# A change to a kernel

A Trainium2 kernel in raw Bass. Each change is traced through the code before it is run; then its result is given, and at the end why.

## The kernel

This version passes the check below. Parts that the changes do not touch are left out, as marked.

~~~python
from contextlib import ExitStack
import numpy as np
import concourse.bass as bass
from concourse import mybir
F32 = mybir.dt.float32
BF16 = mybir.dt.bfloat16
I32 = mybir.dt.int32
ALU = mybir.AluOpType
ACT = mybir.ActivationFunctionType
AX = mybir.AxisListType
NB = 16
T = 128
D = 256
TOK = NB * T
# ... lines 15 to 18 left out
        self.eng, self.fn, self.waits, self.signals, self.value, self.end = eng, fn, waits, False, 0, 0
# ... lines 20 to 30 left out
class Prog:
# ... lines 32 to 39 left out
        self.free, self.step = dict.fromkeys(self.ENGS, 0), 0
    def add(self, eng, fn, waits, cost=200):
        ws = list(flat(waits)) + self.pending[eng]
        self.pending[eng] = []
        for w in ws:
            if isinstance(w, Op):
                w.signals = True
        op = Op(eng, fn, ws)
        self.q[eng].append(op)
        op.end = self.free[eng] = cost + max(
            [self.free[eng]] + [self.LATENCY[w.eng] + w.end for w in ws
                                if isinstance(w, Op) and (w.eng, eng) != ("tensor", "tensor")])
        self.step = max(self.step, op.end)
        return op
# ... lines 54 to 56 left out
    def dma(self, group, out, in_, *waits, eng="sync"):
        group.n += 16
        sem = group.sem
        self.add(eng, lambda e: e.dma_start(out, in_).then_inc(sem, 16), waits).dma = True
        return group
    def stage_end(self):
        last = [self.q[e][-1] for e in ("tensor", "scalar", "vector", "gpsimd") if self.q[e]]
# ... lines 64 to 69 left out
    def mm(self, out, lhsT, rhs, start, stop, *waits, **kw):
        cost = self.per(rhs, 0.42 if rhs.dtype == BF16 else 1.68, 4)
        return self.add("tensor", lambda e: e.matmul(out, lhsT, rhs, start=start, stop=stop, **kw), waits, cost)
    def tr(self, out, in_, ident, *waits):
        return self.add("tensor", lambda e: e.transpose(out, in_, ident), waits, 161)
    def act(self, out, in_, func, *waits, **kw):
        return self.add("scalar", lambda e: e.activation(out, in_, func, **kw), waits, self.per(out, 0.75, 150))
    def elementwise(self, eng, fn, out, waits):
        return self.add(eng, fn, waits, self.per(out, {"vector": 1.05, "scalar": 0.75, "gpsimd": 2.3}[eng]))
    def tt(self, eng, out, a, b, op, *waits):
        return self.elementwise(eng, lambda e: e.tensor_tensor(out, a, b, op), out, waits)
    def ts(self, eng, out, in_, s1, s2, op0, op1, *waits):
        if s2 is None:
            return self.elementwise(eng, lambda e: e.tensor_scalar(out, in_, s1, None, op0), out, waits)
        return self.elementwise(eng, lambda e: e.tensor_scalar(out, in_, s1, s2, op0, op1), out, waits)
# ... lines 85 to 87 left out
    def cp(self, eng, out, in_, *waits):
        if eng == "scalar":
            return self.elementwise(eng, lambda e: e.copy(out, in_), out, waits)
        return self.elementwise(eng, lambda e: e.tensor_copy(out, in_), out, waits)
    def red(self, out, in_, op, *waits, **kw):
        return self.elementwise("vector", lambda e: e.tensor_reduce(out, in_, AX.X, op, **kw), in_, waits)
# ... lines 94 to 133 left out
    def done(self, n, *ops):
        self.readers[n] = list(flat(ops))
        self.open[n] = False
def interleave(k, units, width, apart=0):
    units, live, slots = list(units)[::-1], [], list(range(width))
    start = k.free["tensor"]
    while units or live:
        while units and slots:
            live.append([start, units.pop()(slots[0]), slots.pop(0)])
            start += apart
        u = min(live, key=lambda u: u[0])
        k.step = 0
        op = next(u[1], live)
        if op is live:
            live.remove(u)
            slots.append(u[2])
            continue
        u[0] = op.end if op else k.step or 1 + max(v[0] for v in live)
def split3(k, hi, mid, lo, x, r, tmp, *waits):
    o = k.cp("vector", hi, x, *waits)
# ... lines 154 to 158 left out
class Core:
    BASE = 16512
    def __init__(self, nc, ctx, ins):
        self.nc, self.ins = nc, ins
        k = self.k = Prog(nc, ctx)
        self.names, self.rb, self.used = 0, None, {}
        self.low = self.BASE
        self.X = self.at("X", [128, NB, D], F32)
        self.xT = self.at("xT", [128, 2, TOK], F32)
        self.ident = self.at("ident", [128, 128], F32)
# ... lines 169 to 173 left out
        self.R = self.at("R", [128, 4, D], F32)
        self.st = self.at("st", [128, 4, 12], F32)
# ... lines 176 to 178 left out
        self.ps = ctx.enter_context(nc.psum_tensor("ps", [128, 8, 512], F32))
# ... lines 180 to 195 left out
    def at(self, name, shape, dt, off=None):
        size = int(np.prod(shape[1:])) * (2 if dt == BF16 else 4)
        size = -(-size // 32) * 32
        if off is None:
            off = self.low
            self.low += size
        self.names += 1
        assert off + size <= 229360, (name, off + size)
        return self.nc.alloc_sbuf_tensor_at(f"{name}_{self.names}", list(shape), dt, offset=off)
# ... lines 205 to 207 left out
        self.rb = Ring(list(ids))
        self.rb.readers = [self.used.get(b, []) for b in self.rb.bufs]
    def bank(self):
        n, b, free = self.rb.take()
        return n, self.ps[:, b, :], free
    def accumulate(self, tag, total, lhs, w, *waits):
        n = self.count.get(tag, 0)
        self.count[tag] = n + 1
        for j in range(4):
            t = self.k.mm(self.ps[:, j // 2, 256 * (j % 2):256 * (j % 2) + 256], lhs(j), w,
                          n == 0 and j % 2 == 0, n == total - 1 and j % 2 == 1, *waits,
                          self.accfree if n == 0 else None, skip_group_check=True)
        return t, n == total - 1
# ... lines 221 to 226 left out
        n, p, free = self.bank()
# ... lines 228 to 234 left out
    def rsqrt(self, x, eps, w, *waits, scale=None):
        k = self.k
        y, v, a = w
        if scale is None:
            o = k.ts("vector", v, x, eps, None, ALU.add, None, *waits)
        else:
            o = k.ts("vector", v, x, scale, eps, ALU.mult, ALU.add, *waits)
        o = k.ts("vector", y.bitcast(I32), v.bitcast(I32), 1, None, ALU.logical_shift_right, None, o)
        o = k.ts("vector", y.bitcast(I32), y.bitcast(I32), -1.0, 1597463007.0, ALU.mult, ALU.add, o)
        for _ in range(3):
            o = k.stt(a, y, -0.5, y, ALU.mult, ALU.mult, o)
            o = k.tt("vector", a, a, v, ALU.mult, o)
            o = k.stt(y, a, 1.5, y, ALU.add, ALU.mult, o)
        return o
    def finish(self, g, residual, last=False):
        k = self.k
        R, st, w = self.R, self.st, self.rsq
# ... lines 252 to 269 left out
def bc(ap, n, inner=False):
    if inner:
        return ap.unsqueeze(2).broadcast_to([ap.shape[0], ap.shape[1], n])
    return ap.unsqueeze(1).broadcast_to([ap.shape[0], n, ap.shape[1]])
def g4(ap):
    return ap.rearrange("p (b t) -> p b t", b=4)
def conv(k, acc, p, w, bias, free, *waits):
    o = k.act(acc, p, ACT.Identity, free, *waits, scale=w[:, 3:4], bias=bias)
# ... lines 278 to 283 left out
    k, ins = c.k, c.ins
# ... lines 285 to 316 left out
        F = lambda name, *shape: c.at(f"d{name}{i}", [128, *shape], F32)
# ... lines 318 to 325 left out
    F = lambda name: [b[name] for b in bufs]
    KQ, acc, V, E = F("KQ"), F("acc"), F("V"), F("E")
    NT, RT, Tm, TT, Z = F("NT"), F("RT"), F("T"), F("TT"), F("Z")
    O, G, st, sw = F("O"), F("G"), F("st"), F("sw")
# ... lines 330 to 340 left out
        cols = slice(512 * g, 512 * g + 512)
        n, p, free = c.bank()
# ... lines 343 to 368 left out
    end = [pre] * SLOTS
    def unit(s, g, h):
        cols = slice(512 * g, 512 * g + 512)
# ... lines 372 to 384 left out
        bn, p, free = c.bank()
# ... lines 386 to 392 left out
        bn, p, t = project(3)
# ... lines 394 to 405 left out
        bn, p, t = project(2)
# ... lines 407 to 411 left out
        bn, p, free = c.bank()
# ... lines 413 to 434 left out
        bn, p, free = c.bank()
# ... lines 436 to 464 left out
        bn, p, free = c.bank()
# ... lines 466 to 471 left out
        bn, p, free = c.bank()
# ... lines 473 to 489 left out
        bn, p, free = c.bank()
# ... lines 491 to 497 left out
        end[s], last = c.accumulate(g, 16, lambda j: G[s][:, 128 * j:128 * j + 128], w["wo"][:, h, :], o, w["l2"])
# ... lines 499 to 503 left out
    interleave(c.k, (lambda s, g=g, h=h: unit(s, g, h) for g in range(4) for h in range(16)), SLOTS, APART)
# ... lines 505 to 510 left out
def project_cols(c, out, w, g, free, *waits):
    k = c.k
    for j in range(2):
        o = k.mm(out, w[:, j, :], c.xT[:, j, 512 * g:512 * g + 512], j == 0, j == 1, free,
                 c.xtready[4 * g:4 * g + 4], *waits)
    return o
def transpose4(c, eng, out, src, o, *waits):
    k = c.k
    bn, p, free = c.bank()
    for j in range(4):
        t = k.tr(p[:, 128 * j:128 * j + 128], src(j), c.ident[:, :], o, free)
    e = k.cp(eng, out, p, t, *waits)
    c.rb.done(bn, e)
    return e
def load_self(c):
    k, ins = c.k, c.ins
# ... lines 527 to 533 left out
def self_attention(c, w):
    k = c.k
    SL = 2
    QK = [c.at("aQK", [128, 2, 2, 512], F32) for _ in range(SL)]
    V = [c.at("aV", [128, 4, D], F32) for _ in range(SL)]
    S = [c.at("aS", [128, 4, T], F32) for _ in range(SL)]
    P = [c.at("aP", [128, 4, T], F32) for _ in range(SL)]
    PT = [c.at("aPT", [128, 512], F32) for _ in range(SL)]
    m = [c.at("am", [128, 12], F32) for _ in range(SL)]
    c.banks(range(8))
    end = [None] * SL
    def unit(s, g):
        st = end[s]
# ... lines 547 to 561 left out
        bn, p, free = c.bank()
# ... lines 563 to 574 left out
        pt = transpose4(c, "scalar", PT[s][:, :], lambda j: P[s][:, j, :], e, st)
# ... lines 576 to 588 left out
        for bn, _ in held:
            c.rb.done(bn, f)
        end[s] = [f, t]
    interleave(c.k, (lambda s, g=g: unit(s, g) for g in range(4)), SL)
def load_spline(c):
    k, ins = c.k, c.ins
# ... lines 595 to 601 left out
def spline(c, w):
# ... lines 603 to 605 left out
    XN, W, PR = (c.at(n, [128, 4, D], F32) for n in ("sXN", "sW", "sPR"))
# ... lines 607 to 611 left out
    cs, oc = (c.at(n, [128, 4, 8], F32) for n in ("scs", "soc"))
    m = c.at("sm", [128, 32], F32)
    st, sw = c.at("sst", [128, 4, 8], F32), c.at("ssw", [128, 12], F32)
    c.banks(range(8))
    V = "vector"
# ... lines 617 to 647 left out
        o2 = k.tt(V, PR[:, :, :].rearrange("p b (t j) -> p (b t) j", j=4),
                  XN[:, :, :].rearrange("p b (t j) -> p (b t) j", j=4),
                  bc(oh[:, bs, :].rearrange("p b t -> p (b t)"), 4, True), ALU.mult, o)
        o2 = k.red(xs[:, bs, :], PR[:, :, :].rearrange("p b (t j) -> p b j t", j=4), ALU.add, o2)
# ... lines 652 to 659 left out
    bn, p, free = c.bank()
# ... lines 661 to 675 left out
        bn, p, free = c.bank()
# ... lines 677 to 694 left out
        o1 = k.tt(V, v4(u), xs[:, bs, :], bc(mn, 4, True), ALU.subtract, gt)
# ... lines 696 to 712 left out
        def residual(b, R, free, o=o):
# ... lines 714 to 719 left out
def finish2(c, g, held, ready, release=True):
    f = c.finish(g, lambda b, R, free: c.k.tt("vector", R, rows2(c, held, g, b), c.X[:, b, :], ALU.add, ready, free))
    for bn, _ in held:
        c.rb.done(bn, f)
    return f
def transpose_rows(c, out, src, o, *waits):
# ... lines 726 to 728 left out
        bn, p, free = c.bank()
# ... lines 730 to 738 left out
    k, ins = c.k, c.ins
# ... lines 740 to 748 left out
def retention(c, w):
    k = c.k
    V_ = "vector"
    SL = 2
    F = lambda n, *s: [c.at("r" + n, [128, *s], F32) for _ in range(SL)]
    QE, KT, M1, M2 = F("QE", 2, 2, 512), F("KT", 2, 512), F("M1", 512), F("M2", 512)
    V, G, Rt = F("V", 4, D), F("G", 4, D), F("Rt", 16, T)
    Cn, Sq, GT = F("Cn", 4, D), F("Sq", 4, D), F("GT", 2, 512)
    m, sw = F("m", 128), F("sw", 192)
    c.banks(range(8))
    end = [None] * SL
    def unit(s, g):
        st = end[s]
        for n in range(2):
            for i in range(2):
                b1, p1, free = c.bank()
# ... lines 765 to 768 left out
                b2, p2, free = c.bank()
                t = project_cols(c, p2, w["w"][:, 2 * n + 1, :, 128 * i:128 * i + 128], g, free)
                a2 = k.tt(V_, g4(M2[s][:, :]), g4(p2), bc(w["xp"][:, 2 * n + 1, :], 4), ALU.mult, t)
# ... lines 772 to 792 left out
        for j in range(4):
# ... lines 794 to 805 left out
            for h in range(16):
                hs = slice(16 * h, 16 * h + 16)
# ... lines 808 to 836 left out
        end[s] = [finish2(c, g, held, t), t]
    interleave(c.k, (lambda s, g=g: unit(s, g) for g in range(4)), SL)
def qdq(c, x, s, waits, quant=None):
    k = c.k
    n = x.shape[1]
    V = "vector"
    am, sc, rc = s[:, 0:n], s[:, n:2 * n], s[:, 2 * n:3 * n]
    o = k.red(am, x, ALU.max, waits, apply_absolute_value=True)
    o = k.ts(V, sc, am, float(np.float32(1.0) / np.float32(127.0)), 1e-8, ALU.mult, ALU.max, o)
    o = k.add(V, lambda e: e.reciprocal(rc, sc), [o])
    last = None
    for j in range(n):
        q = k.ts(V, x[:, j, :], x[:, j, :], rc[:, j:j + 1], MAGIC, ALU.mult, ALU.add, o)
        last = q
    q = k.ts(V, x, x, MAGIC, 127.0, ALU.subtract, ALU.min, last)
    for j in range(n):
        last = k.ts(V, x[:, j, :], x[:, j, :], -127.0, sc[:, j:j + 1], ALU.max, ALU.mult, q)
    return last
def load_cross(c):
    k, ins = c.k, c.ins
# ... lines 857 to 868 left out
def cross_attention(c, w):
    k = c.k
    V_ = "vector"
    SL = 2
    F = lambda n, *s: [c.at("x" + n, [128, *s], F32) for _ in range(SL)]
# ... lines 874 to 876 left out
    QT, XT, KE, V = F("QT", 2, 512), F("XT", 2, 512), F("KE", 2, 2, 512), F("V", 4, D)
    XQ, P, PT, O = F("XQ", 4, D), F("P", 16, T), F("PT", 16 * T), F("O", 4, D)
# ... lines 879 to 886 left out
    end = [None] * SL
    def unit(s, g):
        st = end[s]
# ... lines 890 to 901 left out
        for i in range(2):
# ... lines 903 to 905 left out
            for r in range(2):
                ke = k.act(KE[s][:, i, r, :], p, ACT.Identity, t, st, b0, scale=w["par"][:, r:r + 1],
                           bias=bk[:, 2 * i + r:2 * i + r + 1])
# ... lines 909 to 920 left out
        pt = y = None
        for j in range(4):
            ts = slice(128 * j, 128 * j + 128)
            for r in range(4):
# ... lines 925 to 931 left out
                for h in range(4):
                    hh = 8 * (h // 2) + 2 * r + h % 2
                    n = 16 * j + hh
                    ex = k.act(P[s][:, hh, :], p[:, 128 * h:128 * h + 128], ACT.Exp, o, st, y, pt,
                               bias=mx[s][:, 0, n:n + 1], accum_out=mx[s][:, 1, n:n + 1])
                c.rb.done(bn, ex)
                yield
            hs = slice(16 * j, 16 * j + 16)
            r = k.add(V_, lambda e, hs=hs: e.reciprocal(mx[s][:, 2, hs], mx[s][:, 1, hs]), [ex, st])
            for q4 in range(4):
                pt = transpose4(c, V_ if q4 % 2 else "scalar", PT[s][:, 512 * q4:512 * q4 + 512],
# ... lines 943 to 968 left out
        end[s] = [finish2(c, g, held, t), t, y]
    interleave(c.k, (lambda s, g=g: unit(s, g) for g in range(4)), SL)
def load_gated(c):
    k, ins = c.k, c.ins
# ... lines 973 to 982 left out
def gated(c, w):
    k = c.k
    V_ = "vector"
    SL = 2
    G = [c.at("fG", [128, 512], F32) for _ in range(2)]
    H = [c.at("fH", [128, 6, 512], F32) for _ in range(SL)]
# ... lines 989 to 991 left out
    bsd = bc(w["sd"][:, :], 5)
    wd = k.ts("gpsimd", w["dn"][:, 0:5, :], w["dni"][:, 0:5, :], 128.0, None, ALU.subtract, None, w["l"])
    wd2 = k.ts("gpsimd", w["dn"][0:64, 5, :], w["dni"][0:64, 5, :], 128.0, None, ALU.subtract, None, w["l"])
    wd = k.tt("gpsimd", w["dn"][:, 0:5, :], w["dn"][:, 0:5, :], bsd, ALU.mult, wd, w["l"])
    wd = k.tt("gpsimd", w["dn"][0:64, 5, :], w["dn"][0:64, 5, :], w["sd"][0:64, :], ALU.mult, wd2)
    end = [None] * SL
    gfree = Ring(range(2))
    def unit(s, g):
        for n in range(6):
            M = 128 if n < 5 else 64
            cs = slice(128 * n, 128 * n + M)
            bn, p, free = c.bank()
            t = project_cols(c, p[0:M, :], w["gu"][:, 0, :, cs], g, free, wg)
            gi, _, gf = gfree.take()
            a = k.act(G[gi][0:M, :], p[0:M, :], ACT.Silu, t, gf, scale=w["s"][0:M, n:n + 1])
            c.rb.done(bn, a)
            bn, p, free = c.bank()
            t = project_cols(c, p[0:M, :], w["gu"][:, 1, :, cs], g, free)
            h = k.stt(H[s][0:M, n, :], p[0:M, :], w["s"][0:M, 6 + n:7 + n], G[gi][0:M, :], ALU.mult, ALU.mult,
                      t, a, end[s])
            c.rb.done(bn, h)
            gfree.done(gi, h)
            yield
        held = []
        for hh in range(2):
            bn, p, free = c.bank()
            for j in range(2):
                b = 2 * hh + j
                for n in range(6):
                    M = 128 if n < 5 else 64
                    t = k.mm(p[:, 256 * j:256 * j + 256], H[s][0:M, n, 128 * b:128 * b + 128], w["dn"][0:M, n, :],
                             n == 0, n == 5, h, wd, free)
            held.append((bn, p))
            yield
        end[s] = t
        finish2(c, g, held, t)
    interleave(c.k, (lambda s, g=g: unit(s, g) for g in range(4)), SL)
# ... lines 1029 to 1067 stand in the diff
            for j in range(2):
                t = project_rows(c, p[:, 256 * j:256 * j + 256], w["dn"][:, :, 0:256], 4 * g + 2 * h + j, 256, free, w["l"])
            pp.append((bn, p))
            for j in range(2):
# ... lines 1072 to 1174 stand in the diff
         "rp": c.at("hrp", [128, 2, 128], F32), "gm": c.at("hgm", [128, 1], F32), "l": k.loads()}
    k.dma(w["l"], w["par"][:, :], ins["c_par"])
    k.dma(w["l"], w["rp"][:, :, :], ins["c_rowpar"])
    k.dma(w["l"], w["gm"][:, :], ins["h_gamma"])
    k.dma(w["l"], w["ctx"][:, :, :], ins["ctx_2048"].rearrange("b t d -> t b d"))
    return w
def channels(c, w, gamma=False, last=False):
    k = c.k
    V_ = "vector"
    SL = 2
    F = lambda n, *s: [c.at("h" + n, [128, *s], F32) for _ in range(SL)]
    KE, VE, P, PT, m = F("KE", 2, D), F("VE", 2, 2, 128), F("P", 2, 8, D), F("PT", 2, 8, D), F("m", 3, 16)
    par4 = c.at("hpar4", [128, 2], F32)
    p4 = k.ts(V_, par4[:, :], w["par"][:, :], 0.25, None, ALU.mult, None, w["l"])
    c.banks(range(8))
    end = [None] * SL
    def unit(s, g):
        held = []
        for j in range(4):
            b = 4 * g + j
            st = end[s]
            for e in range(2):
                ke = k.act(KE[s][:, e, :], w["ctx"][:, b, :], ACT.Copy, w["l"], p4, st, scale=par4[:, e:e + 1])
            bn, p, free = c.bank()
            for nt in range(2):
                t = k.tr(p[:, 128 * nt:128 * nt + 128], w["ctx"][:, b, 128 * nt:128 * nt + 128], c.ident[:, :],
                         free, w["l"], c.c_ok)
            for e in range(2):
                ve = k.tt(V_, VE[s][:, :, e, :], p[:, 0:256].rearrange("p (n c) -> p n c", n=2), bc(w["rp"][:, e, :], 2),
# ... lines 1204 to 1206 left out
            for r in range(4):
                rs = slice(32 * r, 32 * r + 32)
                for mt in range(2):
                    bn, p, free = c.bank()
                    t = k.mm(p, c.X[rs, b, 128 * mt:128 * mt + 128], KE[s][rs, :, :].rearrange("p e n -> p (e n)"),
                             True, True, ke, free, c.xready[b])
                    i0 = 8 * mt + 2 * r
                    o = k.red(m[s][:, 0, i0:i0 + 2], p.rearrange("p (e n) -> p e n", e=2), ALU.max, t, st, negate=True)
                    for e in range(2):
                        ex = k.act(P[s][:, mt, 2 * r + e, :], p[:, 256 * e:256 * e + 256], ACT.Exp, o, st,
                                   bias=m[s][:, 0, i0 + e:i0 + e + 1], accum_out=m[s][:, 1, i0 + e:i0 + e + 1])
# ... lines 1218 to 1226 left out
                for nt in range(2):
# ... lines 1228 to 1232 left out
                    pt = k.cp("scalar" if nt else V_, PT[s][:, nt, 2 * r:2 * r + 2, :],
# ... lines 1234 to 1255 left out
    interleave(c.k, (lambda s, g=g: unit(s, g) for g in range(4)), SL)
# ... lines 1257 to 1259 left out
    k, ins = c.k, c.ins
# ... lines 1261 to 1266 left out
def ternary(c, w):
    k = c.k
    V_ = "vector"
    SL = 2
    F = lambda n, *s: [c.at("t" + n, [128, *s], F32) for _ in range(SL)]
    XN, st_, sw, m = F("XN", 4, D), F("st", 4, 8), F("sw", 12), F("m", 12)
    QB = [c.at("tQB", [128, 4, D], BF16) for _ in range(SL)]
    QT = [c.at("tQT", [128, 2, 512], BF16) for _ in range(SL)]
    G, PM, PT = F("G", 512), F("PM", 1024), F("PT", 8, 128)
# ... lines 1276 to 1279 left out
    end = [None] * SL
    def unit(s, g):
        st = end[s]
# ... lines 1283 to 1302 left out
        bn, p, free = c.bank()
# ... lines 1304 to 1312 left out
        pt = None
        for b in range(4):
            ts = slice(128 * b, 128 * b + 128)
            for h in range(2):
                hs = slice(512 * h, 512 * h + 512)
# ... lines 1318 to 1329 left out
            for h in range(2):
                pt = transpose4(c, V_ if h else "scalar", PT[s][:, 4 * h:4 * h + 4, :].rearrange("p n t -> p (n t)"),
# ... lines 1332 to 1343 left out
        end[s] = t
        finish2(c, g, held, t)
    interleave(c.k, (lambda s, g=g: unit(s, g) for g in range(4)), SL)
def load_quant(c):
    k, ins = c.k, c.ins
# ... lines 1349 to 1356 left out
def quant(c, w):
    k = c.k
    V_ = "vector"
    SL = 2
    F = lambda n, *s: [c.at("q" + n, [128, *s], F32) for _ in range(SL)]
# ... lines 1362 to 1369 left out
    for n, name in enumerate(("w1", "w2")):
        o = k.red(g1[:, n:n + 1], flat2[name], ALU.max, w["l"], apply_absolute_value=True)
        bn, p, free = c.bank()
# ... lines 1373 to 1375 left out
        bn, p, free = c.bank()
# ... lines 1377 to 1381 left out
        gs = k.ts(V_, g1[:, 8 + n:9 + n], g1[:, 4 + n:5 + n], 1.0 / 16129.0, None, ALU.mult, None, o)
# ... lines 1383 to 1385 left out
    end = [None] * SL
    def rowscale(am, sc, dq, n, o):
        o1 = k.add(V_, lambda e: e.reciprocal(sc, am), [o])
        o1 = k.ts(V_, sc, sc, 127.0, None, ALU.mult, None, o1)
        return o1, k.ts(V_, dq, am, g1[:, 8 + n:9 + n], None, ALU.mult, None, o1)
    def unit(s, g):
        st = end[s]
# ... lines 1393 to 1400 left out
        bn, p, free = c.bank()
# ... lines 1402 to 1410 left out
        for b in range(4):
            ts = slice(128 * b, 128 * b + 128)
            for h in range(2):
                hs = slice(512 * h, 512 * h + 512)
# ... lines 1415 to 1441 left out
        end[s] = t
# ... lines 1443 to 1446 left out
        for bn, _ in held:
            c.rb.done(bn, f)
    interleave(c.k, (lambda s, g=g: unit(s, g) for g in range(4)), SL)
def load_scan(c):
    k, ins = c.k, c.ins
# ... lines 1452 to 1463 left out
def scan(c, w):
    k = c.k
    V_ = "vector"
    SL = 4
    cb, dd, nw = (lambda i: w["s"][:, i:i + 1]), (lambda i: w["s"][:, 34 + i:35 + i]), (lambda i: w["s"][:, 66 + i:67 + i])
    hm = c.at("mhm", [128, TOK], BF16)
    lo = c.at("mlo", [64, TOK], BF16)
# ... lines 1471 to 1474 left out
    BC = c.at("mBC", [128, 2, 512], F32)
    CB = [c.at("mCB", [128, 4, T], F32) for _ in range(2)]
    SQ = [c.at("mSQ", [128, 512], F32) for _ in range(2)]
    sw = c.at("msw", [128, 16], F32)
    F = lambda n, *s: [c.at("m" + n, [128, *s], F32) for _ in range(SL)]
    acc, tn, Z = F("acc", 512), F("tn", 512), F("Z", 512)
    eoff = [c.low + 4096 * i for i in range(SL)]
    E = F("E", 2, 512)
    half = [c.at("mhalf", [64, 512], BF16, eoff[i] + 2048) for i in range(SL)]
    o = k.act(ah[:, 0:1], w["h"][:, 1:2], ACT.Exp, w["l"])
    a_ok = k.ts(V_, ah[:, 1:2], ah[:, 0:1], -1.0, None, ALU.mult, None, o)
# ... lines 1486 to 1492 left out
    end = [None] * SL
    dec, pre, sums, used, squared = {}, {}, {}, {g: [] for g in range(4)}, {}
    def steps(s, g):
        st = end[s]
        x, e, u, d, q = acc[s][0:64, :], tn[s][0:64, :], Z[s][0:64, :], E[s][0:64, 0, :], E[s][0:64, 1, :]
        gs = slice(512 * g, 512 * g + 512)
        bn, p, free = c.bank()
        t = project_cols(c, p[0:64, :], w["in"][:, :, 8448:8512], g, free, w["l"])
        o = k.ts(V_, x, p[0:64, :], w["h"][:, 0:1], None, ALU.add, None, t, st, w["l"])
        c.rb.done(bn, o)
        yield
        a = k.act(e, x, ACT.Abs, o, st)
        a = k.act(e, e, ACT.Exp, a, scale=-1.0)
        yield
        o = k.ts(V_, x, x, 0.0, None, ALU.max, None, a)
        o1 = k.ts(V_, u, e, 1.0, None, ALU.add, None, a, st)
        o2 = k.ts(V_, d, u, 1.0, None, ALU.subtract, None, o1, st)
        l = k.act(u, u, ACT.Ln, o2)
        o3 = k.ts(V_, q, d, 0.0, None, ALU.is_equal, None, o2, st)
        o3 = k.tt(V_, q, q, e, ALU.mult, o3)
        o2 = k.stt(d, d, 0.0, d, ALU.is_equal, ALU.add, o3)
        yield
        o2 = k.add(V_, lambda en: en.reciprocal(d, d), [o2], 3300)
        o2 = k.tt(V_, d, d, e, ALU.mult, o2)
        yield
        o2 = k.tt(V_, d, d, u, ALU.mult, o2, l)
        o2 = k.tt(V_, d, d, q, ALU.add, o2)
        dt = k.tt(V_, x, x, d, ALU.add, o2, o)
        o = k.ts(V_, e, x, ah[:, 1:2], None, ALU.mult, None, dt, a_ok)
        yield
        for j in range(4):
            b = 4 * g + j
            js = slice(128 * j, 128 * j + 128)
            sc = k.add(V_, lambda en, js=js: en.tensor_tensor_scan(
                u[:, js], one[:, :], e[:, js], 0.0, ALU.mult, ALU.add), [o, m1])
            bn, p, free = c.bank()
            t = k.tr(p[:, 0:64], u[:, js], c.ident[0:64, 0:64], sc, free)
            t = k.tr(p[:, 64:128], x[:, js], c.ident[0:64, 0:64], dt)
            c1 = k.ts(V_, col[:, b, 0, :], p[:, 0:64], -1.0, None, ALU.mult, None, t)
            c2 = k.ts(V_, col[:, b, 1, :], p[:, 64:128], 0.5, None, ALU.mult, None, t)
            c.rb.done(bn, c2)
            yield
        sp = split3(k, hm[0:64, gs], hm[64:128, gs], lo[:, gs], u, d, half[s][:, :], sc)
        dec[g] = [sp, c1, c2]
        end[s] = [sp, c2, t]
    def silu_conv(i, g, s, out, st):
        bn, p, free = c.bank()
# ... lines 1540 to 1547 left out
    def shared(s, g):
        st = [end[s], pre.get(g - 1)]
        o = yield from silu_conv(32, g, s, BC[:, 0, :], st)
        yield
        o2 = yield from silu_conv(33, g, s, BC[:, 1, :], [st, o])
        yield
        bn, p, free = c.bank()
        for j in range(4):
            js = slice(128 * j, 128 * j + 128)
            t = k.mm(p[:, js], BC[:, 0, js], BC[:, 1, js], True, True, o, o2, free)
        old = used[g - 2] if g > 1 else None
        q = k.stt(CB[g % 2][:, :, :], g4(p), 0.25, bc(c.tril[:, :], 4), ALU.mult, ALU.mult, t, old, c.c_ok)
        c.rb.done(bn, q)
        squared[g] = k.set("gpsimd", SQ[g % 2][:, :], 0.0, sums.get(g - 2))
        pre[g] = [q, t]
        end[s] = [o2, q, t]
    def unit(s, g, i):
        while g not in pre:
            yield
        st = end[s]
        bn, p, free = c.bank()
# ... lines 1569 to 1576 left out
        while g not in dec:
            yield
        M = []
        for e_ in range(2):
            h = 2 * i + e_
            gs = slice(512 * g, 512 * g + 512)
# ... lines 1583 to 1585 left out
            t = k.mm(g4(p), c.identb[:, :], bc(c.neg[:, :], 4), False, True)
            yield t
            for j in range(4):
                ex = k.act(E[s][:, e_, 128 * j:128 * j + 128], p[:, 128 * j:128 * j + 128], ACT.Exp, t, st,
                           bias=col[:, 4 * g + j, 0, h:h + 1])
            c.rb.done(bn, ex)
            yield t
            M.append(k.tt(V_ if e_ else "gpsimd", g4(E[s][:, e_, :]), g4(E[s][:, e_, :]), CB[g % 2][:, :, :],
                          ALU.mult, ex, pre[g]))
            yield x
        used[g] = used[g][-2 * SL:] + M
        bn, p, free = c.bank()
        for j in range(4):
            t = k.tr(p[:, 128 * j:128 * j + 128], acc[s][:, 128 * j:128 * j + 128], c.ident[:, :], x, free)
# ... lines 1600 to 1605 left out
        bn, p, free = c.bank()
# ... lines 1607 to 1612 left out
        c.rb.done(bn, y)
        y = k.stt(acc[s][:, :], acc[s][:, :], 0.5, Z[s][:, :], ALU.mult, ALU.mult, y, z)
        a = k.act(tn[s][:, :], acc[s][:, :], ACT.Square, y)
        squared[g] = k.tt("gpsimd", SQ[g % 2][:, :], SQ[g % 2][:, :], tn[s][:, :], ALU.add, a, squared[g])
        yield y
        t, last = c.accumulate(g, 32, lambda j: acc[s][:, 128 * j:128 * j + 128], w["wo"][:, i, :], y, wo_ok)
        end[s] = [t, squared[g]]
        if last:
            yield
            bn, p, free = c.bank()
            for j in range(4):
                sums[g] = k.mm(p[:, j:j + 1], SQ[g % 2][:, 128 * j:128 * j + 128], c.ones[:, 0:1], True, True, squared[g], free)
            r = c.rsqrt(p[:, 0:4], 1e-5, [sw[:, 4 * n:4 * n + 4] for n in range(3)], sums[g], scale=1.0 / 4096)
            c.rb.done(bn, r)
# ... lines 1627 to 1636 stand in the diff
    with ExitStack() as ctx:
        c = Core(nc, ctx, ins)
        k = c.k
        todo = STAGES if stages is None else [STAGES[i] for i in stages]
        for n, (load, run) in enumerate(todo):
            c.low = c.free0
            w = load(c)
            run(c, w)
            k.stage_end()
        lo = k.loads()
        for b in range(NB):
            k.dma(lo, out[b], c.X[:, b, :], c.xready[b])
        k.add("sync", lambda e: e.nop(), [lo])
        k.emit()
STAGES = [(load_delta, delta), (load_self, self_attention), (load_spline, spline),
# ... lines 1652 to 1654 left out
def _constants():
# ... lines 1656 to 1658 left out
    lv = np.zeros((128, 8, 128), np.float32)
    for n in range(7):
        z = 1 << n
        m = (t == s) * 1.0 - ((s // (2 * z) == t // (2 * z)) & ((s // z) % 2 == 1) & ((t // z) % 2 == 0))
        lv[:, n, :] = m.T if n == 0 else m
    d = 16
    xs = (np.arange(0, d, 2, dtype=np.float32) + np.float32(0.4 * d)) / np.float32(1.4 * d)
    pos = np.arange(128, dtype=np.float32)
    scale = xs[None, :] ** (pos[:, None] / np.float32(64))
    ang = pos[:, None] * (np.float32(1.0) / np.float32(10000.0) ** (np.arange(8, dtype=np.float32) / np.float32(8)))[None, :]
    sgn = np.tile(np.array([-1, 1], np.float32), 64)[:, None]
    tab = lambda m: np.tile(np.repeat(m, 2, 1).T, (8, 1)).astype(np.float32)
    sn, cs = np.sin(ang).astype(np.float32), np.cos(ang).astype(np.float32)
    inv = np.float32(1.0) / scale
    xpos = np.stack([tab(cs * scale), sgn * tab(sn * scale), tab(cs * inv), sgn * tab(sn * inv)], 1)
    gam = np.float32(1.0) - np.exp(np.linspace(np.log(1.0 / 32), np.log(1.0 / 64), 16, dtype=np.float32)).astype(np.float32)
    dec = np.where(t >= s, gam[:, None, None] ** np.maximum(t - s, 0).astype(np.float32)[None], np.float32(0))
    par = (i // 16 % 2)[:, None] == np.arange(2)[None, :]
    inv = np.float32(1.0) / np.float32(500000.0) ** (np.arange(0, 64, 2, dtype=np.float32) / np.float32(64))
    an = pos[:, None] * inv[None, :]
    tab2 = lambda m: np.tile(np.repeat(m, 2, 1).T, (2, 1))
    rope = np.stack([tab2(np.cos(an)), sgn * tab2(np.sin(an))], 1)
    return {
# ... lines 1682 to 1687 left out
        "c_neg": np.where(s > t, np.float32(-1e30), np.float32(0)).astype(np.float32),
        "c_tril": (s <= t).astype(np.float32),
        "c_levels": lv,
        "c_iota": np.broadcast_to(np.concatenate([np.arange(8), np.arange(64), np.arange(16), np.zeros(8)]).astype(np.float32),
                                  (128, 96)),
    }
def _layout(a):
    import numpy as np
    f = lambda n: np.asarray(a[n])
    L = {}
    cols = lambda v: v.reshape(-1, 128).T
    rows = lambda v: np.broadcast_to(v[None, :], (128, v.shape[0]))
    z16 = np.zeros((256, 16), np.float32)
    L["d_ab"] = np.concatenate([f("L0_attn_Wa"), z16, f("L0_attn_Wb"), z16], 1)
    zb = np.zeros(16, np.float32)
    L["d_abb"] = np.concatenate([f("L0_attn_ba"), zb, f("L0_attn_bb"), zb])[:, None]
    cw = [f(f"L0_attn_{n}conv_w").reshape(16, 128, 4).transpose(1, 0, 2).reshape(128, 64) for n in "qkv"]
    cb = [f(f"L0_attn_{n}conv_b").reshape(16, 128).T for n in "qkv"]
    L["d_small"] = np.concatenate(cw + cb + [f("L0_attn_ln_g")[:, None], f("L0_attn_ln_b")[:, None],
                                             np.zeros((128, 32), np.float32)], 1)
    L["a_w"] = np.stack([f(f"L0_xattn_W{n}").T for n in "qkv"])
    L["a_b"] = np.concatenate([cols(f("L0_xattn_bq")), cols(f("L0_xattn_bk"))], 1)
    L["a_bv"] = rows(f("L0_xattn_bv"))
    L["s_gb"] = np.stack([rows(f("L0_ffn_ln_gamma")), rows(f("L0_ffn_ln_beta"))], 1)
    L["s_sl"] = rows(f("L0_ffn_spline_slopes").reshape(-1)).reshape(128, 256, 16)
    L["s_tab"] = np.concatenate([f("L0_ffn_spline_bases").reshape(64, 64), f("L0_ffn_spline_slopes").reshape(64, 64),
                                 f("L0_ffn_output_scale")[:, None]], 1)
    nat = lambda n: f(f"L1_attn_W_{n}").transpose(1, 0, 2).reshape(256, 256)
    swap = lambda m: m.reshape(256, 128, 2)[:, :, ::-1].reshape(256, 256)
    L["r_w"] = np.stack([nat("Q"), swap(nat("Q")), nat("K"), swap(nat("K")), nat("V"), f("L1_attn_W_G"), f("L1_attn_W_O")])
    L["r_gn"] = np.stack([rows(f("L1_attn_gn_weight")), rows(f("L1_attn_gn_bias"))], 1)
    L["x_wkv"] = f("L1_xattn_wkv").T
    L["x_b"] = np.concatenate([cols(f("L1_xattn_bq")), cols(f("L1_xattn_bkv")[:256])], 1)
    L["x_bv"] = rows(f("L1_xattn_bkv")[256:])
    L["x_bp"] = f("L1_xattn_bp")[None, :]
    L["f_gate"], L["f_up"], L["f_down"] = (f(f"L1_ffn_wq_{n}").T for n in ("gate", "up", "down"))
    z64 = np.zeros(64, np.float32)
    L["f_s"] = np.concatenate([cols(np.concatenate([f(f"L1_ffn_s_{n}"), z64])) for n in ("gate", "up")], 1)
    L["f_sd"] = rows(f("L1_ffn_s_down"))
    wkd = f("L2_attn_w_kv_down").T
    kr = wkd[:, 64:]
# ... lines 1729 to 1739 stand in the diff
    L["t_dn"] = f("L2_ffn_W_d").T
    L["q_w1"], L["q_w2"] = f("L3_ffn_W1").T, f("L3_ffn_W2").T
    L["q_b1"], L["q_b2"] = rows(f("L3_ffn_B1")), rows(f("L3_ffn_B2"))
    L["m_in"], L["m_wo"] = f("L3_attn_W_in").T, f("L3_attn_W_out").T
    L["m_cw"] = f("L3_attn_conv_w").reshape(34, 128, 4).transpose(1, 0, 2)
    L["m_s"] = np.concatenate([cols(f("L3_attn_conv_b")), cols(np.repeat(f("L3_attn_D_param"), 64)),
                               cols(f("L3_attn_norm_w"))], 1)
    L["m_h"] = np.stack([f("L3_attn_dt_bias"), f("L3_attn_A_log")], 1)
    return L
_DIRECT = ["x", "L0_attn_Wq", "L0_attn_Wk", "L0_attn_Wv", "L0_attn_Wg", "L0_attn_Wo", "mask_BxSxS2_ff0", "L1_xattn_wq", "L1_xattn_wp", "ctx_2048"]
def kernel(**inputs):
    import numpy as _np
    import concourse.bacc as _bacc
    from concourse import mybir as _mybir
    from concourse.bass_utils import run_bass_kernel_spmd as _run
# ... lines 1755 to 1758 left out
    arrays, ins = {}, {}
# ... lines 1760 to 1762 left out
        ins[name] = nc.dram_tensor(f"in_{name}", a.shape, _mybir.dt.from_np(a.dtype), kind="ExternalInput").ap()
    out = nc.dram_tensor("out_0", (16, 128, 256), _mybir.dt.float32, kind="ExternalOutput").ap()
# ... lines 1765 to 1767 left out
~~~

## The check

Each version is built for the chip and then run in the instruction-level simulator with its race detector on. The run must end, and the outputs must be finite and agree with the reference within bounds. A version can fail by a data race, a semaphore race, a deadlock, NaN or inf, wrong values, a read of memory that it has not written, or a refusal by the build. The simulator fills memory that was never written with NaN and refuses most reads of bytes that still belong to an earlier tile.

## Change 1, to the kernel above

~~~diff
--- before.py
+++ after.py
@@ -1029,39 +1029,59 @@
 def load_latent(c):
     k, ins = c.k, c.ins
     w = {"dn": c.at("ldn", [128, 2, 512], F32), "nw": c.at("lnw", [128, 3], F32),
-         "qu": c.at("lqu", [128, 2, 4096], F32), "ku": c.at("lku", [64, 4096], F32),
+         "q": c.at("lq", [128, 2, 16, 128], F32), "sw": c.at("lsw", [128, 2, 1024], F32),
+         "qT": c.at("lqT", [128, 16, 192], F32), "kvT": c.at("lkvT", [128, 16, 2, 64], F32),
          "wo": c.at("lwo", [128, 16, D], F32), "cs": c.at("lcs", [128, 2, T], F32), "l": k.loads(), "l2": k.loads()}
     k.dma(w["l"], w["dn"][:, :, :], ins["l_dn"].rearrange("(c p) n -> p c n", p=128))
     k.dma(w["l"], w["nw"][:, :], ins["l_nw"])
     k.dma(w["l"], w["cs"][:, :, :], ins["c_rope"])
-    k.dma(w["l2"], w["qu"][:, 0, :], ins["l_qu"][0:128, :])
-    k.dma(w["l2"], w["qu"][0:64, 1, :], ins["l_qu"][128:192, :])
-    k.dma(w["l2"], w["ku"][:, :], ins["l_ku"])
+    k.dma(w["l2"], w["qT"][:, :, :], ins["l_qT"])
+    k.dma(w["l2"], w["kvT"][:, :, :, :], ins["l_kvT"])
+    for name in ("q", "sw"):
+        src = ins["l_" + name]
+        dst = w[name][:, :, :, :].rearrange("p c h n -> p c (h n)") if name == "q" else w[name][:, :, :]
+        k.dma(w["l2"], dst[:, 0, :], src[0:128, :])
+        k.dma(w["l2"], dst[0:64, 1, :], src[128:192, :])
     k.dma(w["l2"], w["wo"][:, :, :], ins["l_wo"].rearrange("(h p) n -> p h n", p=128))
     return w
 def latent(c, w):
     k = c.k
     V_ = "vector"
-    SL = 2
+    SL = 4
     SC = 192.0 ** -0.5
+    B = c.at("lB", [128, 8, D], F32)
+    G2 = lambda n, *s: [c.at("l" + n, [128, *s], F32) for _ in range(2)]
+    CN, CQ, KK, RA, RB = G2("CN", 4, 320), G2("CQ", 2, 512), G2("KK", 2, 512), G2("RA", 512), G2("RB", 512)
+    sg, sn = G2("sg", 8), G2("sn", 24)
     F = lambda n, *s: [c.at("l" + n, [128, *s], F32) for _ in range(SL)]
-    CN, CQ, CK, KR = F("CN", 4, 256), F("CQ", 2, 512), F("CK", 512), F("KR", 512)
-    sg, sw = F("sg", 8), F("sw", 24)
-    QR, M2 = F("QR", 512), F("M2", 512)
-    QN, KN, V, P, PT, OT, m = F("QN", 512), F("KN", 512), F("V", 512), F("P", 4, T), F("PT", 512), F("OT", 512), F("m", 16)
+    QA, M2, P, PT, m = F("QA", 2, 512), F("M2", 512), F("P", 2, 4, T), F("PT", 2, 512), F("m", 2, 16)
+    OT = M2
     c.accumulators()
+    for n in range(2):
+        for i, rows in ((0, 128), (1, 64)):
+            bn, p, free = c.bank()
+            for h in range(8):
+                t = k.mm(p[0:rows, 64 * h:64 * h + 64], w["qT"][:, 8 * n + h, 128 * i:128 * i + rows],
+                         w["kvT"][:, 8 * n + h, 0, :], True, True, w["l2"], free)
+            a_ok = k.cp("scalar", w["q"][0:rows, i, 8 * n:8 * n + 8, :].rearrange("p (q e) n -> p q (e n)", e=2)[:, :, 64:192],
+                        p[0:rows, :].rearrange("p (q n) -> p q n", n=128), t)
+            c.rb.done(bn, a_ok)
+    for n in range(4):
+        bn, p, free = c.bank()
+        for q in range(2):
+            for e in range(2):
+                h = 4 * n + 2 * q + e
+                t = k.mm(p[64 * e:64 * e + 64, 256 * q:256 * q + 256], w["kvT"][:, h, 1, :], w["wo"][:, h, :], True, True,
+                         w["l2"], free)
+        b_ok = k.act(B[:, 2 * n:2 * n + 2, :], p.rearrange("p (q n) -> p q n", q=2), ACT.Copy, t, w["l"],
+                     scale=w["nw"][:, 2:3])
+        c.rb.done(bn, b_ok)
     end = [None] * SL
-    gend = {}
-    ready = {}
-    def rope(p1, p2, t1, t2, b1, b2, out, tmp, *waits):
-        a1 = k.tt(V_, g4(out), g4(p1), bc(w["cs"][:, 0, :], 4), ALU.mult, t1, waits)
-        a2 = k.tt(V_, g4(tmp), g4(p2), bc(w["cs"][:, 1, :], 4), ALU.mult, t2, waits)
-        c.rb.done(b1, a1)
-        c.rb.done(b2, a2)
-        return k.tt("gpsimd", out, out, tmp, ALU.add, a1, a2)
-    def prelude(g):
-        s = g % SL
-        st = gend.get(g - 2)
+    used, ready = {g: [] for g in range(4)}, {}
+    def shared(s, g):
+        while g > 1 and len(used[g - 2]) < 8:
+            yield
+        s, st = g % 2, used[g - 2] if g > 1 else None
         pp = []
         for h in range(2):
             bn, p, free = c.bank()
@@ -1072,103 +1092,112 @@
                 b = 2 * h + j
                 k.act(CN[s][:, b, 0:192], p[:, 256 * j:256 * j + 192], ACT.Square, t, st, accum_out=sg[s][:, b:b + 1])
                 o = k.act(CN[s][:, b, 192:256], p[:, 256 * j + 192:256 * j + 256], ACT.Square, accum_out=sg[s][:, 4 + b:5 + b])
+        yield
         o1 = k.ts(V_, sg[s][:, 0:4], sg[s][:, 0:4], 1.0 / 192, None, ALU.mult, None, o)
         o1 = k.ts(V_, sg[s][:, 4:8], sg[s][:, 4:8], 1.0 / 64, None, ALU.mult, None, o1)
-        o1 = c.rsqrt(sg[s][:, 0:8], 1e-6, [sw[s][:, 8 * i:8 * i + 8] for i in range(3)], o1, st)
+        o1 = c.rsqrt(sg[s][:, 0:8], 1e-6, [sn[s][:, 8 * i:8 * i + 8] for i in range(3)], o1, st)
         for h in range(2):
             bn, p = pp[h]
             for j in range(2):
                 b = 2 * h + j
-                k.ts(V_, CN[s][:, b, 0:192], p[:, 256 * j:256 * j + 192], sw[s][:, b:b + 1], None, ALU.mult, None, o1, o)
-                o2 = k.ts(V_, CN[s][:, b, 192:256], p[:, 256 * j + 192:256 * j + 256], sw[s][:, 4 + b:5 + b], None,
-                          ALU.mult, None)
+                k.ts(V_, CN[s][:, b, 0:192], p[:, 256 * j:256 * j + 192], sn[s][:, b:b + 1], None, ALU.mult, None, o1, o)
+                for r in (192, 256):
+                    o2 = k.ts(V_, CN[s][:, b, r:r + 64], p[:, 256 * j + 192:256 * j + 256], sn[s][:, 4 + b:5 + b], None,
+                              ALU.mult, None, st)
             c.rb.done(bn, o2)
         yield
-        for i, (lo, n, out) in enumerate(((0, 128, CQ[s][:, 0, :]), (128, 64, CQ[s][0:64, 1, :]), (192, 64, CK[s][0:64, :]))):
+        for i, (lo, n) in enumerate(((0, 128), (128, 64), (192, 128))):
             bn, p, free = c.bank()
             for j in range(4):
                 t = k.tr(p[0:n, 128 * j:128 * j + 128], CN[s][:, j, lo:lo + n], c.ident[:, :], o2, free)
-            e = k.act(out, p[0:n, :], ACT.Copy, t, st, w["l"], scale=w["nw"][0:n, i:i + 1])
+            if i < 2:
+                e = k.act(CQ[s][0:n, i, :], p[0:n, :], ACT.Copy, t, st, w["l"], scale=w["nw"][0:n, i:i + 1])
+            else:
+                k.act(KK[s][64:128, 0, :], p[64:128, :], ACT.Copy, t, st, w["l"], scale=w["nw"][64:128, 2:3])
+                e = k.act(KK[s][0:64, 1, :], p[0:64, :], ACT.Copy, t, st, w["l"], scale=w["nw"][0:64, 2:3])
             c.rb.done(bn, e)
-        yield
-        b1, p1, f1 = c.bank()
-        t1 = project_cols(c, p1, w["dn"][:, :, 256:384], g, f1)
-        b2, p2, f2 = c.bank()
-        t2 = project_cols(c, p2, w["dn"][:, :, 384:512], g, f2)
-        kr = rope(p1, p2, t1, t2, b1, b2, KR[s][:, :], M2[s][:, :], st, w["l"], end[0], end[1])
-        ready[g] = [e, kr]
-        yield
-    def up(p, M0, g, free, *waits):
-        s = g % SL
-        k.mm(p, w["qu"][:, 0, M0:M0 + 128], CQ[s][:, 0, :], True, False, free, *waits)
-        return k.mm(p, w["qu"][0:64, 1, M0:M0 + 128], CQ[s][0:64, 1, :], False, True)
+            yield
+        a = []
+        for n, out in ((0, RA), (1, RB)):
+            bn, p, free = c.bank()
+            t = project_cols(c, p, w["dn"][:, :, 256 + 128 * n:384 + 128 * n], g, free)
+            a.append(k.tt(V_, g4(out[s][:, :]), g4(p), bc(w["cs"][:, n, :], 4), ALU.mult, t, st, w["l"]))
+            c.rb.done(bn, a[-1])
+            yield
+        r0 = k.tt("gpsimd", KK[s][0:64, 0, :], RA[s][0:64, :], RB[s][0:64, :], ALU.add, a, st)
+        r1 = k.tt("gpsimd", KK[s][64:128, 1, :], RA[s][64:128, :], RB[s][64:128, :], ALU.add, a, st)
+        ready[g] = [e, r0, r1]
+    def up(p, w0, w1, s, free, *waits):
+        k.mm(p, w0, CQ[s][:, 0, :], True, False, free, *waits)
+        return k.mm(p, w1, CQ[s][0:64, 1, :], False, True)
     def unit(s, g, pr):
-        gs = g % SL
-        if pr == 0:
-            yield from prelude(g)
         while g not in ready:
             yield
-        st = end[s]
-        rd = ready[g]
-        b1, p1, f1 = c.bank()
-        t1 = up(p1, 2048 + 128 * pr, g, f1, rd, w["l2"])
-        b2, p2, f2 = c.bank()
-        t2 = up(p2, 3072 + 128 * pr, g, f2)
-        qr = rope(p1, p2, t1, t2, b1, b2, QR[s][:, :], M2[s][:, :], st, rd)
-        yield
+        st, gs, rd = end[s], g % 2, ready[g]
+        bn, p, free = c.bank()
+        ps = slice(128 * pr, 128 * pr + 128)
+        t = up(p, w["sw"][:, 0, ps], w["sw"][0:64, 1, ps], gs, free, rd, w["l2"])
+        yield t
+        m2 = k.tt(V_, g4(M2[s][:, :]), g4(p), bc(w["cs"][:, 1, :], 4), ALU.mult, t, st, w["l"])
+        c.rb.done(bn, m2)
+        qa = []
         for e in range(2):
             h = 2 * pr + e
-            hs = slice(64 * e, 64 * e + 64)
-            bn, p, free = c.bank()
-            t = up(p, 128 * h, g, free)
-            qn = k.cp("scalar", QN[s][:, :], p, t, st)
-            c.rb.done(bn, qn)
-            bn, p, free = c.bank()
-            t = k.mm(p, w["ku"][:, 128 * h:128 * h + 128], CK[gs][0:64, :], True, True, free)
-            kn = k.cp("scalar", KN[s][:, :], p, t, st)
-            c.rb.done(bn, kn)
-            yield
-            bn, p, free = c.bank()
-            for j in range(4):
-                ts = slice(128 * j, 128 * j + 128)
-                t = k.mm(p[:, ts], CK[gs][0:64, ts], w["ku"][:, 2048 + 128 * h:2048 + 128 * h + 128], True, True, free)
-            v = k.cp(V_, V[s][:, :], p, t, st)
-            c.rb.done(bn, v)
-            yield
+            bn, p, free = c.bank()
+            t = up(p, w["q"][:, 0, h, :], w["q"][0:64, 1, h, :], gs, free, a_ok)
+            yield t
+            rot, lat = slice(64 * e, 64 * e + 64), slice(64 - 64 * e, 128 - 64 * e)
+            a = k.tt(V_, g4(QA[s][rot, e, :]), g4(p[rot, :]), bc(w["cs"][rot, 0, :], 4), ALU.mult, t, st)
+            a2 = k.cp("scalar", QA[s][lat, e, :], p[lat, :], t, st, a)
+            c.rb.done(bn, a, a2)
+            a = k.tt("gpsimd", QA[s][rot, e, :], QA[s][rot, e, :], M2[s][rot, :], ALU.add, a, m2)
+            qa.append([a, a2])
+            yield t
+        bo, po, fo = c.bank()
+        for e in range(2):
             bn, p, free = c.bank()
             k.mm(g4(p), c.neg[:, :], bc(c.identb[:, :], 4), True, False, free, skip_group_check=True)
             for j in range(4):
                 ts = slice(128 * j, 128 * j + 128)
-                k.mm(p[:, ts], QN[s][:, ts], KN[s][:, ts], False, False, qn, kn, skip_group_check=True)
-                t = k.mm(p[:, ts], QR[s][hs, ts], KR[gs][hs, ts], False, j == 3, qr, rd, skip_group_check=True)
-            o = k.red(m[s][:, 0:4], g4(p), ALU.max, t, st, negate=True)
-            o = k.ts(V_, m[s][:, 0:4], m[s][:, 0:4], SC, None, ALU.mult, None, o)
+                t = k.mm(p[:, ts], QA[s][:, e, ts], KK[gs][:, e, ts], False, j == 3, qa[e], skip_group_check=True)
+            yield t
+            me = m[s][:, e, :]
+            o = k.red(me[:, 0:4], g4(p), ALU.max, t, st, negate=True)
+            o = k.ts(V_, me[:, 0:4], me[:, 0:4], SC, None, ALU.mult, None, o)
             for j in range(4):
-                ex = k.act(P[s][:, j, :], p[:, 128 * j:128 * j + 128], ACT.Exp, o, st, scale=SC, bias=m[s][:, j:j + 1],
-                           accum_out=m[s][:, 4 + j:5 + j])
+                ex = k.act(P[s][:, e, j, :], p[:, 128 * j:128 * j + 128], ACT.Exp, o, st, scale=SC, bias=me[:, j:j + 1],
+                           accum_out=me[:, 4 + j:5 + j])
             c.rb.done(bn, ex)
             yield
-            r = k.add(V_, lambda x: x.reciprocal(m[s][:, 8:12], m[s][:, 4:8]), [ex])
+            r = k.add(V_, lambda x, me=me: x.reciprocal(me[:, 8:12], me[:, 4:8]), [ex])
+            pn = k.tt("gpsimd", P[s][:, e, :, :], P[s][:, e, :, :], bc(me[:, 8:12], 128, True), ALU.mult, r)
+            yield
+            bn, p, free = c.bank()
             for j in range(4):
-                pn = k.ts("gpsimd", P[s][:, j, :], P[s][:, j, :], m[s][:, 8 + j:9 + j], 1.0, ALU.mult, ALU.mult, r)
-            yield
-            pt = transpose4(c, V_, PT[s][:, :], lambda j: P[s][:, j, :], pn, st)
-            yield
-            bn, p, free = c.bank()
+                t = k.tr(p[:, 128 * j:128 * j + 128], P[s][:, e, j, :], c.ident[:, :], pn, free)
+            yield t
+            pt = k.cp(V_, PT[s][:, e, :], p, t, st)
+            c.rb.done(bn, pt)
+            yield
             for j in range(4):
                 ts = slice(128 * j, 128 * j + 128)
-                t = k.mm(p[:, ts], V[s][:, ts], PT[s][:, ts], True, True, v, pt, free)
-            ot = k.cp("scalar", OT[s][:, :], p, t, st)
-            c.rb.done(bn, ot)
-            yield
-            st, last = c.accumulate(g, 16, lambda j: OT[s][:, 128 * j:128 * j + 128], w["wo"][:, h, :], ot)
-        end[s] = st
-        gend.setdefault(g, []).append(st)
+                t = k.mm(po[64 * e:64 * e + 64, ts], CN[gs][:, j, 192:256], PT[s][:, e, ts], True, True, pt, fo)
+        yield
+        ot = k.cp("scalar", OT[s][:, :], po, t, st)
+        c.rb.done(bo, ot)
+        yield
+        t, last = c.accumulate(g, 8, lambda j: OT[s][:, 128 * j:128 * j + 128], B[:, pr, :], ot, b_ok)
+        end[s] = t
+        used[g].append(t)
         if last:
             yield
             c.accfree = c.finish(g, lambda b, R, free: k.tt(
-                V_, R, c.ps[:, b % 4 // 2, 256 * (b % 2):256 * (b % 2) + 256], c.X[:, b, :], ALU.add, st, free))
-    interleave(c.k, (lambda s, g=g, pr=pr: unit(s, g, pr) for g in range(4) for pr in range(8)), SL)
+                V_, R, c.ps[:, b % 4 // 2, 256 * (b % 2):256 * (b % 2) + 256], c.X[:, b, :], ALU.add, t, free))
+    units = []
+    for g in range(4):
+        units.insert(len(units) - (4 if g else 0), lambda s, g=g: shared(s, g))
+        units += [lambda s, g=g, pr=pr: unit(s, g, pr) for pr in range(8)]
+    interleave(k, units, SL)
 def load_channels(c):
     k, ins = c.k, c.ins
     w = {"ctx": c.at("hctx", [128, NB, D], F32), "par": c.at("hpar", [128, 2], F32),
@@ -1627,10 +1656,9 @@
             c.accfree = c.finish(g, lambda b, R, free: k.stt(
                 R, c.ps[:, b % 4 // 2, 256 * (b % 2):256 * (b % 2) + 256], sw[:, b % 4:b % 4 + 1], c.X[:, b, :],
                 ALU.mult, ALU.add, t, r, free))
-    units = []
+    units = [lambda s, g=g: steps(s, g) for g in range(4)]
     for g in range(4):
-        at = len(units) - (6 if g else 0)
-        units[at:at] = [lambda s, g=g: steps(s, g), lambda s, g=g: shared(s, g)]
+        units.insert(len(units) - (4 if g else 0), lambda s, g=g: shared(s, g))
         units += [lambda s, g=g, i=i: unit(s, g, i) for i in range(32)]
     interleave(k, units, SL)
 def program(nc, ins, out, stages=None):
@@ -1729,11 +1757,15 @@
     sw2 = lambda m: m.reshape(m.shape[0], -1, 2)[:, :, ::-1].reshape(m.shape)
     L["l_dn"] = np.concatenate([f("L2_attn_w_q_down").T, wkd[:, :64], kr, kr, sw2(kr), sw2(kr)], 1)
     qn = np.concatenate([f("L2_attn_q_norm_w"), z64])
-    L["l_nw"] = np.concatenate([cols(qn), np.concatenate([f("L2_attn_kv_norm_w"), z64])[:, None]], 1)
-    qu = f("L2_attn_w_q_up").T.reshape(192, 16, 192)
-    qr = qu[:, :, 128:].reshape(192, 1024)
-    L["l_qu"] = np.concatenate([qu[:, :, :128].reshape(192, 2048), qr, sw2(qr)], 1)
-    L["l_ku"] = f("L2_attn_w_kv_up").T.reshape(64, 16, 2, 128).transpose(0, 2, 1, 3).reshape(64, 4096)
+    L["l_nw"] = np.concatenate([cols(qn), np.tile(f("L2_attn_kv_norm_w"), 2)[:, None]], 1)
+    qu = f("L2_attn_w_q_up").reshape(16, 192, 192)
+    L["l_qT"] = qu[:, :128, :].transpose(1, 0, 2)
+    qr = qu[:, 128:, :].transpose(2, 0, 1)
+    L["l_sw"] = sw2(qr.reshape(192, 1024))
+    qa = np.zeros((192, 16, 128), np.float32)
+    qa[:, 0::2, :64], qa[:, 1::2, 64:] = qr[:, 0::2], qr[:, 1::2]
+    L["l_q"] = qa.reshape(192, 2048)
+    L["l_kvT"] = f("L2_attn_w_kv_up").reshape(16, 2, 128, 64).transpose(2, 0, 1, 3)
     L["l_wo"] = f("L2_attn_w_o").T
     L["h_gamma"] = np.broadcast_to(f("L3_xattn_gamma").reshape(1, 1), (128, 1))
     L["t_gu"] = np.stack([f("L2_ffn_W_g").T, f("L2_ffn_W_u").T])
~~~

### Trace

1. Inventory in diff order.
 - `load_latent`: `qu`/`ku` become `q`, `sw`, `qT`, `kvT`, DMAs in `w["l2"]`.
 - `latent`: SL 2 to 4, new `B`; two copies of `CN, CQ, KK, RA, RB, sg, sn`, four of `QA, M2, P, PT, m`; `OT = M2`; two weight-product loops.
 - Prelude becomes `shared`, CN widened to 320 columns.
 - `unit`: absorbed scores, `bo` held over both heads, accumulate total 8.
 - `scan`: all four `steps` first, `shared` inserted 4 before the end.
 - `_layout`: `l_nw`, `l_qT`, `l_sw`, `l_q`, `l_kvT`.

2. Host shapes. `qu` is (16,192,192) as head, output, rank. `l_qT` is (128,16,192), matching `qT`. `qr` is (192,16,64); `l_sw` is (192,1024), `l_q` (192,2048). Rows 0:128 and 128:192 fill c=0 and c=1. `l_kvT` is (128,16,2,64). Old `ku` used the same (16,2,128) split, so index 0 is K and 1 is V. Names match `"l_" + name`.

3. Does the product land in the right columns of `q`? Even heads hold rope in 0:64, odd heads in 64:128. Each 256-column pair is written at 64:192: the even head's upper half and the odd head's lower half. PSUM column `64 * h` gives even then odd, 128 per pair. For n=0, h=0..7, 512 columns: one bank. Rows are 128, then 64. Each matmul is a complete start/stop group, so the zero-region clearing described on the Trainium skill's PSUM page harms no partial sum. The copies follow `t`, which waits for `l2`; the DMA on the same `q` bytes has landed.

4. Is `B` right? h = 4n+2q+e writes rows 64e..64e+63, columns 256q; the copy goes to `B[:, 2n+q]`, so block pr holds heads 2pr and 2pr+1. Scale `nw[:, 2:3]` is now the kv norm tiled twice, so both halves are scaled. At n=3 the last head is 15 and the last block 7. The PV operand is the unweighted CN; the weight is applied once, in B.

5. `shared` for g=0. Squares fill `sg` 0:8, rsqrt fills `sn` 0:8. CN columns 192:256 and 256:320 are both written from the same PSUM columns. Could the second copy precede rsqrt? The preceding `k.ts` on the same vector queue waits on `o1, o`; the queue is strict FIFO, so later instructions follow that wait. The third transpose takes 192:320, exactly the width. KK[64:128,0] and KK[0:64,1] get latent rows; rope adds fill KK[0:64,0] and KK[64:128,1]. All 128 rows of both halves are written. RA/RB rows duplicate rope because `l_dn` repeats kr.

6. Reuse at g=2: `while g > 1 and len(used[g - 2]) < 8` holds until eight accumulate ops exist. The first Square waits on these. Do they cover CN reads by PV and KK reads by scores? Both are earlier on tensor, whose matmuls complete in program order. RA/RB reads are covered since every unit's first matmul waits on `rd` with r0 and r1. At g=3 the same with `used[1]`.

7. `unit` for pr=0. The sw product gives M2 rows 0:64 for head 0 and 64:128 for head 1. For e=0, rot is 0:64 and lat 64:128; for e=1 reversed, the same as `q` and KK. The vector write waits on `t, st`; the scalar copy waits on `a`, so the two engines do not read that bank together. The gpsimd add touches SBUF only and waits on both producers, and `qa[e]` carries add and copy into the score matmul. `a_ok` is the last scalar copy of the first loop over n, so every `q` block precedes it.

8. Does `OT = M2` clobber? M2's last readers are both gpsimd adds, and score matmuls waited on `qa[0]` and `qa[1]`. `ot` waits on the later PV `t`. The next unit's M2 write waits on `end[s]`, the accumulate that read OT. Closed.

9. P, PT, m in slot reuse: Exp and reduction wait on `st`; old P and m consumers precede the old transposes, and old PT reads precede `end[s]`. The reciprocal waits on `ex`, `pn` on `r`, transposes on `pn`. The lambda binds `me=me`. The reduction yields a [128,4] column set, Exp writes me[4:8] before the reciprocal, and me[8:12] is broadcast to [128,4,128].

10. PV: lhsT [128,64], rhs [128,128], output `po[64e:64e+64, ts]`; e=0 and e=1 use different quadrants and four column blocks fill the bank. `ot` reads 128 written rows. Scores put the mask in first, then one K=128 matmul per j, stopping at j=3: one accumulation group.

11. Accumulators: total is 8, B waited through `b_ok`. Could group 1 start before group 0 finishes? unit(0,7) starts before unit(1,0) and their work is equal; the last accumulate is followed by one yield and finish. The printed order favours the correct sequence, though `interleave` depends on costs.

12. Banks: four units may hold `bo` plus `bn`, eight against the six left beside two accumulator banks. `Ring.take` is left out, so whether and how an open bank is skipped cannot be settled; the pile-up needs all four between QK and softmax. This stays a risk.

13. Space. Loads: 4096+32+16384+8192+12288+8192+16384+1024 = 66592. B 8192. Pairs 2 × 17536 = 35072. Slots 4 × 14464 = 57856. Sum 167712. Printed core: 16512+16384+16384+512+4096+192 = 54080. Total 221792, leaving 7568 for small hidden constants; no printed excess.

14. Scan: `steps` write per-g columns of `hm`, `lo`, `col`, and take slots 0..3 with `end[s]` chained. shared(g) reads `pre.get(g-1)`, present because units of g-1 required it; at g=2, `sums[0]` exists since 28 units of group 1 have been drawn. Units poll `pre` and `dec`, whose makers precede them in the list. No cycle.

15. Weighing: the algebra, layouts and orderings close. The riskiest new access is `ot` overwriting M2, closed by the score matmuls waiting on `qa[e]` and `ot` waiting on `t`. What remains is bank holding with four slots, and to a lesser degree the unseen core buffers. The forecast is a pass.

Verdict before the run: it passes the check (chance of passing: 77 in 100).

### Result

The version was refused by the build.

~~~text
AssertionError: ring too short
  line 146, in interleave: op = next(u[1], live)
  line 1158, in unit: bn, p, free = c.bank()
  line 211, in bank: n, b, free = self.rb.take()
  line 129, in take: assert not all(self.open), "ring too short"
~~~

## Trying a fix

Step 12 found it: line 1158 is the score bank of `unit`, taken while `bo` is open, the eight-against-six count behind "ring too short". The repair must keep one open bank per unit; `PT` stores both heads, so `bo` can wait until after their loop.

~~~diff
--- before.py
+++ after.py
@@ -1154,5 +1154,5 @@
             qa.append([a, a2])
             yield t
-        bo, po, fo = c.bank()
+        pts = []
         for e in range(2):
             bn, p, free = c.bank()
@@ -1179,8 +1179,11 @@
             pt = k.cp(V_, PT[s][:, e, :], p, t, st)
             c.rb.done(bn, pt)
-            yield
+            pts.append(pt)
+            yield
+        bo, po, fo = c.bank()
+        for e in range(2):
             for j in range(4):
                 ts = slice(128 * j, 128 * j + 128)
-                t = k.mm(po[64 * e:64 * e + 64, ts], CN[gs][:, j, 192:256], PT[s][:, e, ts], True, True, pt, fo)
+                t = k.mm(po[64 * e:64 * e + 64, ts], CN[gs][:, j, 192:256], PT[s][:, e, ts], True, True, pts, fo)
         yield
         ot = k.cp("scalar", OT[s][:, :], po, t, st)
~~~

Each `unit` now keeps at most one bank open across a yield, and `shared` at most two, so four slots hold at most five of the likely six banks. Both products wait on `pts`, `ot` on the last of them, and no buffer grows. The order of accumulation between groups shifts with the costs, and the build never reached `scan`; either may hide a second fault. A pass is still the likelier result. Chance of passing: 71 in 100.

The patched version failed with a data race.

~~~text
RaceCondition: Serialization hazard (Pool instruction with Q7 core 0 reading SBUF partitions 64-79 then Pool instruction with Q7 core 4 reading SBUF partitions 64-79): the earlier instruction is Pool instruction #287 and engine Pool is only synchronized with Pool instructions through #282 when the current instruction issues; two Q7 cores both reading, or both writing, the same 16 SBUF partitions at the same time can corrupt data and hang the Pool engine (seen on trn2 hardware). Make the Pool engine wait for the earlier instruction's completion before it issues the current one.
Earlier instruction:
I-45832 :  PL TensorTensor wait:S[s_vector]>=3643 out=[dt.float32@lQA_225_273_set+66048:[[1024, 64], [1, 512]]] in=[dt.float32@lQA_225_273_set+66048:[[1024, 64], [1, 512]], dt.float32@lM2_229_277_set+32768:[[512, 64], [1, 512]]] op=AluOpType.add  update:S[s_gpsimd]++1
Current instruction:
[cut]
~~~

### A second try, on top of the first

The first fault is gone: the whole kernel was built, and a second fault that it hid now shows. The earlier instruction, Pool #287, is the `"gpsimd"` add into `QA` for e=1: 66048 = 64 * 1024 + 512, so it starts at partition 64, where Q7 core 0 serves 64-79. The current instruction is cut. Core 4 reads 64-79 when an operand starts at partition 0, so it is likely another slot's 128-row `pn`, whose waits do not cover #287. The change put both on Pool; `r1`, at 64:128, has the same slip. The repair needs one mapping of cores throughout: moving the two additions at partition 64 to the vector engine leaves every printed Pool operand of `latent` starting at 0, whatever slots interleave.

~~~diff
--- before.py
+++ after.py
@@ -1126,5 +1126,5 @@
             yield
         r0 = k.tt("gpsimd", KK[s][0:64, 0, :], RA[s][0:64, :], RB[s][0:64, :], ALU.add, a, st)
-        r1 = k.tt("gpsimd", KK[s][64:128, 1, :], RA[s][64:128, :], RB[s][64:128, :], ALU.add, a, st)
+        r1 = k.tt(V_, KK[s][64:128, 1, :], RA[s][64:128, :], RB[s][64:128, :], ALU.add, a, st)
         ready[g] = [e, r0, r1]
     def up(p, w0, w1, s, free, *waits):
@@ -1151,5 +1151,5 @@
             a2 = k.cp("scalar", QA[s][lat, e, :], p[lat, :], t, st, a)
             c.rb.done(bn, a, a2)
-            a = k.tt("gpsimd", QA[s][rot, e, :], QA[s][rot, e, :], M2[s][rot, :], ALU.add, a, m2)
+            a = k.tt(V_ if e else "gpsimd", QA[s][rot, e, :], QA[s][rot, e, :], M2[s][rot, :], ALU.add, a, m2)
             qa.append([a, a2])
             yield t
~~~

No printed Pool operand of `latent` starts at 64 any more, so one core serves each block of 16 partitions. The moved additions keep their waits, and both inputs of each start at partition 64, in one quadrant. No space or bank is added. The changed costs may reorder units, which could let one group's accumulation overtake another's, and the run has not yet shown `scan` clean. A pass remains likelier than a failure. Chance of passing: 76 in 100.

The patched version passed the check.

The run confirms both patches together under the check; the patched version was not run on a chip. They cure both faults. Given up are running one head's PV before the other head's scores and two additions on Pool. "The repair must keep one open bank per unit" is too strong: with three slots, two each fit six banks. "The change put both on Pool" is false: `pn` was there before, and so was the addition, over 128 partitions in `rope`. "The repair needs one mapping of cores throughout" is too strong as well: by the message, making Pool wait for the earlier instruction would also do.

## Why change 1 failed

A bank is taken while the program is generated, and a generator suspended at a yield keeps its banks open; the message and `interleave` show this. Before, two slots ran, and a unit closed both rope banks before yielding.

Formerly every printed Pool operand of `latent` covered 128 partitions.

On a chip. The build refuses this version, so no program exists and nothing reaches a chip.

The trace in hindsight. Step 12 counted "eight against the six left", then set the count aside because `Ring.take` was left out and because "the pile-up needs all four between QK and softmax". That window is too narrow: `bo` stays open until `c.rb.done(bo, ot)`, across the transposes and PV. Nor are all four second banks needed: four `bo` and two `bn` already exhaust six.

The printed `interleave` resumes the live generator with the smallest time, so near-equal units can advance side by side. The count of six is inferred from `accumulate`, which writes banks 0 and 1; `accumulators` is left out. However a ring treats open banks, six cannot supply a seventh. Following the four slots through these yields would have shown that the shortage was within reach, though some of the costs that order the units are left out.

Step 7 checked the memory and the waits of the gpsimd add but not its start partition. Setting the half at partition 64 beside the 128-row `pn` of another slot would have shown a hazard of the reported kind; that `pn` is the other instruction of the message stays an inference, since that part is cut.

Step 15 said that the orderings close, which is false: the race message shows two Pool instructions with no wait between them. It named the M2 overwrite as the riskiest access and left the bank count as a residue. The patched version keeps that overwrite and passed.

To carry over. When a change raises the number of interleaved units or holds a PSUM bank across yields, add the banks every other suspended unit can hold at each yield and the most that the resumed unit has open at once before its next yield, and compare the sum with the ring after the accumulator banks are taken off. When it moves the start partition of a Pool operand, compare which Q7 core then serves each 16 partitions with the other Pool instructions that no wait separates from it.
